# A change to a kernel

A Trainium2 kernel in Tile. Each change is traced through the code before it is run; then its result is given, and at the end why.

## The inputs

From the reference program:

~~~python
kernel_name = 'mk_conv_attn_hybrid_d2_conv_nchw128_a59702'
def setup_inputs(seed: int = 0):
    np.random.seed(seed)
    _w = jnp.asarray
    def _rec_inputs():
        import jax
        import jax.numpy as jnp
        _gk = jax.random.key(seed)
        x = -0.0006537 + 1.001 * jax.random.normal(jax.random.fold_in(_gk, 1), (8, 128, 48, 48), jnp.float32)
        return x
    x = _rec_inputs()
    def _L0_conv_setup():
        import jax, jax.numpy as jnp
        import numpy as np
        EMB = 16
        def _pos_table(side_len, d=EMB):
            pe = np.array([[p / np.power(10000.0, 2 * (j // 2) / d) for j in range(d)] if p != 0 else np.zeros(d) for p in range(side_len)])
            pe[1:, 0::2] = np.sin(pe[1:, 0::2])
            pe[1:, 1::2] = np.cos(pe[1:, 1::2])
            return jnp.asarray(pe, dtype=jnp.float32)
        def _pos_embeddings(side_len, d=EMB):
            t = _pos_table(side_len, d).reshape(d, side_len)
            px = jnp.broadcast_to(t[:, :, None], (d, side_len, side_len))
            py = jnp.broadcast_to(t[:, None, :], (d, side_len, side_len))
            return jnp.concatenate([px, py], axis=0)
        key = jax.random.key(seed)
        ks = jax.random.split(key, 7)
        B, C, S = (8, 128, 48)
        K = V = 128
        Cin = C + 2 * EMB
        sc = 0.02
        return {'x': jax.random.normal(ks[0], (B, C, S, S), dtype=jnp.float32), 'Wq': jax.random.normal(ks[1], (K, Cin), dtype=jnp.float32) * sc, 'bq': jax.random.normal(ks[2], (K,), dtype=jnp.float32) * sc, 'Wk': jax.random.normal(ks[3], (K, Cin), dtype=jnp.float32) * sc, 'bk': jax.random.normal(ks[4], (K,), dtype=jnp.float32) * sc, 'Wv': jax.random.normal(ks[5], (V, Cin), dtype=jnp.float32) * sc, 'bv': jax.random.normal(ks[6], (V,), dtype=jnp.float32) * sc}
    _L0_conv_all = _L0_conv_setup()
    _L0_conv_in = {k: v for k, v in _L0_conv_all.items() if k in ('Wq', 'bq', 'Wk', 'bk', 'Wv', 'bv', )}
    del _L0_conv_all
    def _L1_attn_setup():
        import jax, jax.numpy as jnp
        import numpy as np
        TEMPERATURE = 1.0
        key = jax.random.key(seed)
        x = jax.random.normal(key, (4, 4096, 128), dtype=jnp.float32)
        return {'x': x}
    _L1_attn_all = _L1_attn_setup()
    _L1_attn_in = {k: v for k, v in _L1_attn_all.items() if k in ()}
    del _L1_attn_all
    def _L1_ffn_setup():
        import jax, jax.numpy as jnp
        import numpy as np
        BN_EPS = 1e-05
        key = jax.random.key(seed)
        k1, k2, k3 = jax.random.split(key, 3)
        B, T, I, H = (64, 2048, 128, 128)
        x = jax.random.normal(k1, (B, T, I), dtype=jnp.float32)
        W = jax.random.normal(k2, (H, I), dtype=jnp.float32) * (1.0 / np.sqrt(I))
        V = jnp.linalg.qr(jax.random.normal(k3, (H, H), dtype=jnp.float32))[0]
        gamma = jnp.ones((H,), dtype=jnp.float32)
        beta = jnp.zeros((H,), dtype=jnp.float32)
        return {'x': x, 'W': W, 'V': V, 'gamma': gamma, 'beta': beta}
    _L1_ffn_all = _L1_ffn_setup()
    _L1_ffn_in = {k: v for k, v in _L1_ffn_all.items() if k in ('W', 'V', 'gamma', 'beta', )}
    del _L1_ffn_all
    return {
        "x": x,
        "L0_conv_Wq": _L0_conv_in["Wq"],
        "L0_conv_bq": _L0_conv_in["bq"],
        "L0_conv_Wk": _L0_conv_in["Wk"],
        "L0_conv_bk": _L0_conv_in["bk"],
        "L0_conv_Wv": _L0_conv_in["Wv"],
        "L0_conv_bv": _L0_conv_in["bv"],
        "L1_ffn_W": _L1_ffn_in["W"],
        "L1_ffn_V": _L1_ffn_in["V"],
        "L1_ffn_gamma": _L1_ffn_in["gamma"],
        "L1_ffn_beta": _L1_ffn_in["beta"],
    }
~~~

## The kernel

This version passes the check below. Parts that the changes do not touch are left out, as marked.

~~~python
import math
from collections import deque
from contextlib import ExitStack
from functools import partial
import numpy as np
import concourse.bass as bass
import concourse.tile as tile
from concourse import mybir
from concourse.bass import ds, ts
from concourse.masks import make_identity
from concourse._compat import with_exitstack
F32 = mybir.dt.float32
# ... lines 13 to 16 left out
DRAM = bass.MemoryType.DRAM
# ... lines 18 to 37 left out
    py = np.broadcast_to(t[:, None, :], (EMB, side, side))
# ... lines 39 to 41 left out
def general_path(ctx: ExitStack, tc: tile.TileContext, x, wq, bq, wk, bk, wv, bv, w_ffn, v_ffn, gamma, beta, pe, out):
    nc = tc.nc
    B, C, H, W = x.shape
    N = H * W
    P = 128
# ... lines 47 to 49 left out
    QC = 384
    NQ = N // QC
    QB = QC // P
# ... lines 53 to 55 left out
    dpool = ctx.enter_context(tc.tile_pool(name="dram", bufs=1, space=DRAM))
    xs = cpool.tile([P, N, B], F32, tag="xs", name="xs")
    t2_d = dpool.tile([P, B, N], F32, tag="t2_d", name="t2_d")
# ... lines 59 to 77 left out
    with ExitStack() as actx:
        apool = actx.enter_context(tc.tile_pool(name="aconst", bufs=1))
        big = actx.enter_context(tc.tile_pool(name="big", bufs=1))
        big2 = actx.enter_context(tc.tile_pool(name="big2", bufs=2))
# ... lines 82 to 96 left out
        def load_x(b):
            xbuf[b] = big2.tile([P, N], F32, tag="x", name=f"x_{b}")
            for h in range(2):
                nc.sync.dma_start(xbuf[b][:, ts(h, N // 2)], x_v[b, :, ts(h, N // 2)])
# ... lines 101 to 140 left out
        tp = psum_t("tp_ffn")
# ... lines 142 to 151 left out
        def group_norm(b):
            xt = xbuf[b]
            c = {}
            def part1():
                st = small.tile([P, NQ, 6], F32, tag="gn_st", name=f"gn_st_{b}")
                for j in range(NQ):
                    nc.vector.bn_stats(st[:, j, :], xt[:, ts(j, QC)])
# ... lines 159 to 205 left out
        def causal_attention(b, q, k, vT):
            xt = xbuf[b]
            xhT = big.tile([P, NB, P], F32, tag="xhT", name=f"xhT_{b}")
            xh = big2.tile([P, N], F32, tag="xhat", name=f"xh_{b}")
# ... lines 210 to 212 left out
            def scores(i):
# ... lines 214 to 216 left out
                for j, (m0, n) in enumerate(chunks(i)):
                    s = psum_s(f"s_{b}_{i}_{j}") if j < 4 else psum_o(f"s_{b}_{i}_{j}")
                    nc.tensor.matmul(s[:, :n], q[:, ts(i, P)], k[:, ds(m0, n)], start=True, stop=True)
# ... lines 220 to 240 left out
            def attend(i, ps, cs):
# ... lines 242 to 251 left out
                def product(j, pT):
                    m0, n = ch[j]
                    for m in range(0, n, P):
                        blk = (m0 + m) // P
                        nc.tensor.matmul(o[:, 0:P], pT[:, ds(m, P)], vT[:, ts(blk, P)], start=(blk == 0), stop=(blk == i))
# ... lines 257 to 274 left out
            def tail(i, on):
                c = {}
                def residual():
                    tp = psum_t(f"tr_{b}_{i}")
                    nc.tensor.transpose(tp[:, 0:P], on, ident)
                    nc.vector.tensor_add(xt[:, ts(i, P)], xt[:, ts(i, P)], tp[:, 0:P])
                def tokens():
                    tp = psum_t(f"tt_{b}_{i}")
                    nc.tensor.transpose(tp[:, 0:P], xt[:, ts(i, P)], ident)
# ... lines 284 to 293 left out
                def back():
                    tp = psum_t(f"tb_{b}_{i}")
                    nc.tensor.transpose(tp[:, 0:P], xhT[:, i, :], ident)
                    nc.scalar.copy(xh[:, ts(i, P)], tp[:, 0:P])
                    done[0] += 1
                return [residual, tokens, normed, back]
# ... lines 300 to 312 left out
            return xhT, xh, done
        def full_attention(b, xhT, xh, done):
            xt = xbuf[b]
            LAG = 2
            def tail(j, o, acc):
                c = {}
                cols = ts(j, QC)
                def residual():
# ... lines 321 to 326 left out
                    nc.gpsimd.tensor_add(t2, r, xt[:, cols])
                    nc.sync.dma_start(t2_d[:, b, cols], t2)
                    c["t2"] = t2
                def tokens():
                    tp = psum_t(f"t2t_{b}_{j}")
                    for g in range(QB):
                        nc.tensor.transpose(tp[:, ts(g, P)], c["t2"][:, ts(g, P)], ident)
# ... lines 334 to 336 left out
                    for g in range(QB):
                        st = small.tile([P, 6], F32, tag="st2", name=f"st2_{b}_{j}_{g}")
                        nc.vector.bn_stats(st, x2[:, ts(g, P)])
# ... lines 340 to 343 left out
                def normed():
                    x2 = c["x2"]
                    for g in range(QB):
                        nc.vector.tensor_scalar(
                            x2[:, ts(g, P)], x2[:, ts(g, P)], c["mv"][:, g, 0:1], c["rs"][:, g : g + 1], ALU.subtract, ALU.mult
                        )
                def back():
                    tp = psum_t(f"t2b_{b}_{j}")
                    for g in range(QB):
                        nc.tensor.transpose(tp[:, ts(g, P)], c["x2"][:, ts(g, P)], ident)
                    nc.scalar.copy(xs[:, cols, b], tp[:, :QC])
                def statistics():
                    tp = psum_t(f"wx_{b}_{j}")
                    nc.tensor.matmul(tp[:, :QC], w1T, xs[:, cols, b], start=True, stop=True)
                    nc.vector.bn_stats(stats[:, b * NQ + j, :], tp[:, :QC])
                return [residual, tokens, normed, back, statistics]
            for j in range(NQ):
# ... lines 361 to 363 left out
                for m in range(NB + LAG):
                    if m < NB:
# ... lines 366 to 368 left out
                        nc.tensor.matmul(s[:, :QC], xh[:, ts(m, P)], xh[:, ts(j, QC)], start=True, stop=True)
# ... lines 370 to 394 left out
    with ExitStack() as rctx:
# ... lines 396 to 400 left out
        def load_t2(j):
            t2buf[j] = rp.tile([P, B, TS], F32, tag="t2r", name=f"t2r_{j}")
            nc.sync.dma_start(t2buf[j], t2_d[:, :, ts(j, TS)])
# ... lines 404 to 424 left out
        def inputs(j):
            z = ps_z.tile([P, TZ, B], F32, tag="z", name=f"z_{j}")
            nc.tensor.matmul(z, waT, xs[:, ts(j, TZ), :], start=True, stop=False)
# ... lines 428 to 458 left out
class Stream:
    HOP = 0.15
    def __init__(self):
        self.now, self.chains = 0.0, []
        self.free = {"DVE": 0.0, "ACT": 0.0, "POOL": 0.0}
# ... lines 464 to 474 left out
    def add(self, steps, after=0.0):
# ... lines 476 to 483 left out
        end = self.spend(cost, chain.at) if cost else max(self.now, chain.at)
# ... lines 485 to 487 left out
        for _ in range(2):
# ... lines 489 to 500 left out
def fast_path(ctx: ExitStack, tc: tile.TileContext, x, pe, w_ffn, out, x_tok, w_qkv, w_pos, v_t, gamma_beta, flag):
    nc = tc.nc
    B, C, H, W = x.shape
    N = H * W
    P = 128
# ... lines 506 to 508 left out
    QC = 384
    NQ = N // QC
    QB = QC // P
# ... lines 512 to 515 left out
    dpool = ctx.enter_context(tc.tile_pool(name="dram", bufs=1, space=DRAM))
# ... lines 517 to 520 left out
    t2_d = dpool.tile([P, B, N], F32, tag="t2_d", name="t2_d")
    LM = LS - 4
    t2l_d = dpool.tile([P, LS - LM, B, SG], F32, tag="t2l_d", name="t2l_d")
    t2s_d = dpool.tile([P, SEG_GROUPS - 1, B, LS, SG], F32, tag="t2s_d", name="t2s_d")
    posb_d = dpool.tile([P, NQ, 3, QC], F32, tag="posb_d", name="posb_d")
    SQ = 32
    R = P // SQ
# ... lines 528 to 544 left out
    with ExitStack() as actx:
# ... lines 546 to 565 left out
        def chunk_tile(tag, name, holder=None, steps=0, bufs=2):
            if holder is not None:
                before = holders.setdefault(tag, deque([({}, 0)] * bufs))
                old, n = before.popleft()
                before.append((holder, steps))
                if "chain" in old:
                    st.advance(old["chain"], n)
            return (work if bufs == 2 else work1).tile([P, QC], F32, tag=tag, name=name)
# ... lines 574 to 576 left out
        def load_x(b, pieces=2):
            xbuf[b] = big.tile([P, N], F32, tag="x", name=f"x_{b}")
            for h in range(pieces):
                nc.sync.dma_start(xbuf[b][:, ts(h, N // pieces)], x_v[b, :, ts(h, N // pieces)])
# ... lines 581 to 616 left out
        same = apool.tile([P, R, SQ], F32, tag="same", name="same")
        nc.gpsimd.memset(same, 0.0)
        for r in range(1 - R, R):
            nc.gpsimd.affine_select(
                out=same, in_=same, compare_op=ALU.not_equal, fill=1.0, base=r * SQ, pattern=[[0, R], [-1, SQ]], channel_multiplier=1
            )
        mine = apool.tile([P, NQ - 1, R, QB], F32, tag="mine", name="mine")
        nc.gpsimd.memset(mine, 1.0)
        nc.gpsimd.affine_select(
            out=mine, in_=mine, compare_op=ALU.is_ge, fill=0.0, base=0, pattern=[[0, NQ - 1], [-SQ, R], [0, QB]], channel_multiplier=1
        )
        nc.gpsimd.affine_select(
            out=mine, in_=mine, compare_op=ALU.is_ge, fill=0.0, base=SQ - 1, pattern=[[0, NQ - 1], [SQ, R], [0, QB]], channel_multiplier=-1
        )
        roots = [apool.tile([P, SQ], F32, tag=f"roots_{i}", name=f"roots_{i}") for i in range(2)]
        roots_t = [apool.tile([P, SQ], F32, tag=f"roots_t_{i}", name=f"roots_t_{i}") for i in range(2)]
        for r in roots:
            nc.gpsimd.memset(r, 0.0)
        CAUSAL_FAR, FULL_FAR = True, False
# ... lines 636 to 640 left out
        def group_norm(b):
            xt = xbuf[b]
            c = {}
            def part1():
                gs = small2.tile([P, NQ, 6], F32, tag="gn_st", name=f"gn_st_{b}")
                for j in range(NQ):
                    nc.vector.bn_stats(gs[:, j, :], xt[:, ts(j, QC)])
# ... lines 648 to 667 left out
            return [(part1, 0.0, [("DVE", 3.6)]), (part2, 0.15, [("DVE", 0.6)]), (part3, 0.15, [("DVE", 0.15), ("POOL", 0.9)])]
        keys, vals, queries, largest, projected = {}, {}, {}, {}, {}
        pos, pos_loads, made = {}, {}, {}
        def positions(n, j):
# ... lines 672 to 676 left out
            pe_c = pe_sb[n // (NQ // 2)][: NPE + 1, ts(n % (NQ // 2), QC)]
# ... lines 678 to 683 left out
            nc.scalar.copy(made[n][:, j, :], ps[:, :QC])
            if j == 2:
                nc.sync.dma_start(posb_d[:, n], made[n])
        def load_positions(b, n):
# ... lines 688 to 692 left out
            if b < B:
                pos_loads[b, n] = st.add([(f, 0.0, [])], st.free["DVE"] - st.now)
        def project(b, n):
            cols = ts(n, QC)
            c = {}
            def normed():
# ... lines 699 to 708 left out
                c["xn"] = chunk_tile("xn", f"xn_{b}_{n}", c, 4)
                nc.vector.tensor_scalar(c["xn"], xbuf[b][:, cols], mg, rs, ALU.subtract, ALU.mult)
            def part(j):
                def f():
                    xn = c["xn"]
                    ps = psum_s(f"pj_{b}_{n}_{j}")
                    if j < 2:
                        nc.tensor.matmul(ps[:, :QC], wT[:, j, :], xn, start=True, stop=True)
                    else:
                        for m in range(0, QC, P):
                            nc.tensor.matmul(ps[:, ds(m, P)], xn[:, ds(m, P)], wT[:, j, :], start=True, stop=True)
                    z = chunk_tile("z", f"z_{b}_{n}_{j}")
                    nc.vector.tensor_add(z, ps[:, :QC], c["pb"][:, j, :])
                    if j == 0:
                        queries[b, n] = qp.tile([P, QC], F32, tag="q", name=f"q_{b}_{n}")
                    dst = (queries[b, n], keys[b][:, cols], vals[b][:, cols])[j]
                    nc.vector.scalar_tensor_tensor(dst, z, 0.01, z, ALU.mult, ALU.max)
                    c[j] = dst
                    if j == 2:
                        for i in range(2):
                            nc.vector.tensor_reduce(
                                largest[b][:, i, n : n + 1], c[i], AX.X, ALU.max, apply_absolute_value=True
                            )
                        load_positions(*divmod(b * NQ + n + 2, NQ))
                        if n + 1 < EARLY:
                            project(b, n + 1)
                        if n == NQ - 1 and b + 1 < B:
                            st.add([(partial(load_x, b + 1), 0.0, [])], 5.0)
                return f
            steps = [(normed, 0.0, [("DVE", 0.75)])]
            steps += [(part(j), QC * US, [("DVE", 0.0 if j < 2 else 4.5)]) for j in range(3)]
            c["chain"] = projected[b, n] = st.add(steps)
        def bounds(b):
            qk = small2.tile([P, 2], F32, tag="qk", name=f"qk_{b}")
            nc.vector.tensor_reduce(qk, largest[b], AX.X, ALU.max)
            nc.vector.tensor_mul(bound[:, b : b + 1], qk[:, 0:1], qk[:, 1:2])
        def moments(y, name, tag):
            mv = small.tile([P, QB, 2], F32, tag=f"mv_{tag}", name=f"mv_{name}")
            for g in range(QB):
                s6 = small.tile([P, 6], F32, tag=f"st_{tag}", name=f"st_{name}_{g}")
                nc.vector.bn_stats(s6, y[:, ts(g, P)])
                nc.vector.bn_aggr(mv[:, g, :], s6)
            ve = small.tile([P, QB], F32, tag=f"ve_{tag}", name=f"ve_{name}")
            nc.vector.tensor_scalar_add(ve, mv[:, :, 1], 1e-5)
            return mv, ve
        def root(ve, name, tag):
            rs = small.tile([P, QB], F32, tag=f"rs_{tag}", name=f"rs_{name}")
            nc.gpsimd.tensor_tensor(rs, ve, mhalf, ALU.pow)
            return rs
        def normalize(dst, y, mv, rs):
            for g in range(QB):
                nc.vector.tensor_scalar(dst[:, ts(g, P)], y[:, ts(g, P)], mv[:, g, 0:1], rs[:, g : g + 1], ALU.subtract, ALU.mult)
        def transposed(src, name):
            tp = psum_t(name)
            for g in range(QB):
                nc.tensor.transpose(tp[:, ts(g, P)], src[:, ts(g, P)], ident)
            return tp
        def turned_back(src, name):
            tp = psum_t(name)
            out_ap = tp[:, :QC].rearrange("p (a g r) -> p g a r", a=R, g=QB)
            for g in range(QB):
                nc.tensor.transpose(out_ap[:, g], src[:, ts(g, P)], ident)
            return tp
        def turn_result(o, name, holder, blocks_first):
            ot = chunk_tile("o", f"ot_{name}", holder, 1)
            dst, src = ot.rearrange("p (a g c) -> p a g c", a=R, g=QB), o[:, :QC]
            if blocks_first:
                dst, src = dst.rearrange("p a g c -> p g a c"), src.rearrange("p (g a r) -> p g a r", a=R, g=QB)
            else:
                src = src.rearrange("p (a g r) -> p a g r", a=R, g=QB)
            nc.vector.transpose(dst, src)
            return ot
        def token_major(holder, ot, name, tag, steps):
            d = dpool.tile([P, QC], F32, tag=f"o_{tag}", name=f"o_d_{name}")
            def store():
                nc.sync.dma_start(d, ot)
            def load():
                holder["o"] = to = chunk_tile(tag, f"to_{name}", holder, steps, bufs=1)
                src = d.rearrange("(k r) (a f) -> a r k f", r=SQ, a=R)
                for r in range(R):
                    nc.sync.dma_start(to[ts(r, SQ)].rearrange("r (k f) -> r k f", k=R), src[r])
            return [(store, 0.0, [("", 5.0)]), (load, 0.0, [("", 5.0)])]
        def block_of(to, g):
            return to.rearrange("p (k g c) -> p g k c", g=QB, c=SQ)[:, g]
        def by_block(tile_ap):
            return tile_ap.rearrange("p (g a r) -> p a g r", a=R, g=QB)
# ... lines 795 to 800 stand in the diff
            @staticmethod
            def items():
                chunks = []
                for j in range(NQ):
                    others, own = list(range(QB * j)), list(range(QB * j, QB * (j + 1)))
                    chunks.append(others[:QB] + own + others[QB:])
                return listed(chunks)
            @staticmethod
            def offset(j, m):
                return max(0, m - QB * j) * P
            def begin(self, j, m, first):
                b = self.b
                if first:
                    st.finish(projected[b, j])
                    if j + EARLY < NQ:
                        project(b, j + EARLY)
                    if j == NQ - 1:
                        bounds(b)
                off = self.offset(j, m)
                s = psum_s(f"s_{b}_{j}_{m}")
                nc.tensor.matmul(s[:, off:QC], keys[b][:, ts(m, P)], queries[b, j][:, off:], start=True, stop=True)
                p = pp.tile([P, QC], F32, tag="p", name=f"p_{b}_{j}_{m}")
                nc.scalar.activation(p[:, off:], s[:, off:QC], AF.Exp, scale=SCALE)
                ops = [("ACT", 0.16 + (QC - off) * 0.00085)]
                if m >= QB * j:
                    nc.gpsimd.tensor_mul(p[:, off : off + P], p[:, off : off + P], triu)
                    ops.append(("POOL", 0.5))
                return p, st.then(st.spend((QC - off) * US), ops)
            def product(self, j, m, o, p, ready, first, last):
                b, off = self.b, self.offset(j, m)
                nc.tensor.matmul(o[:, off:QC], vals[b][:, ts(m, P)], p[:, off:], start=first, stop=last)
                st.spend((QC - off) * US, ready)
                if first:
                    self.sums[j] = (p, None)
                    return
                if self.sums[j][1] is None:
                    self.whose[j] = {}
                    a = chunk_tile("acc", f"acc_{b}_{j}", self.whose[j], 2 if CAUSAL_FAR and j < NQ - 1 else 1)
                    if off:
                        nc.vector.tensor_copy(a[:, :off], self.sums[j][0][:, :off])
                    nc.vector.tensor_add(a[:, off:], self.sums[j][0][:, off:], p[:, off:])
                    self.sums[j] = (None, a)
                else:
                    a = self.sums[j][1]
                    nc.vector.tensor_add(a[:, off:], a[:, off:], p[:, off:])
                st.then(ready, [("DVE", 0.15 + (QC - off) * 0.00105)])
            def after(self, j, o):
                b = self.b
                cols = ts(j, QC)
                acc = self.sums.pop(j)[1]
                c = self.whose.pop(j)
                far = CAUSAL_FAR and j < NQ - 1
                if far:
                    ot = turn_result(o, f"c_{b}_{j}", c, False)
                    at = st.then(st.now, [("DVE", 0.57)])
                    through = token_major(c, ot, f"c_{b}_{j}", "toc", 5)
                else:
                    o_sb = chunk_tile("o", f"oc_{b}_{j}", c, 3)
                    nc.scalar.copy(by_block(o_sb), o[:, :QC].rearrange("p (a g r) -> p a g r", a=R, g=QB))
                    at = st.then(st.now, [("ACT", 0.5)])
                    through = []
# ... lines 862 to 868 stand in the diff
                def sums():
                    tp = psum_t(f"dn_{b}_{j}")
                    k = R * QB
                    nc.tensor.matmul(tp[:, :k], same.rearrange("p a c -> p (a c)"), c["parts"], start=True, stop=True)
                    own = small.tile([P, R, QB], F32, tag="ownc", name=f"ownc_{b}_{j}")
                    nc.vector.tensor_mul(own.rearrange("p a g -> p (a g)"), tp[:, :k], mine[:, 0].rearrange("p a g -> p (a g)"))
                    ri = small.tile([P, QB], F32, tag="ric", name=f"ric_{b}_{j}")
                    nc.vector.tensor_reduce(ri, own.rearrange("p a g -> p g a"), AX.X, ALU.add)
                    nc.vector.reciprocal(ri, ri)
                    c["ri"] = ri
                def residual():
                    to = None if far else transposed(o_sb, f"oc_t_{b}_{j}")
                    for g in range(QB):
                        yg = y[:, ts(g, P)]
                        if far:
                            yg = yg.rearrange("p (k c) -> p k c", k=R)
                        nc.vector.scalar_tensor_tensor(
                            yg, block_of(c["o"], g) if far else to[:, ts(g, P)], c["ri"][:, g : g + 1], yg, ALU.mult, ALU.add
                        )
                    t1_tok[b, j] = y
                    c["mv"], c["ve"] = moments(y, f"c{b}_{j}", "l1")
                def rooted():
                    c["rs"] = root(c["ve"], f"c{b}_{j}", "l1")
                def normed():
                    if j == 0:
                        x_hat[b] = (
                            big.tile([P, NB, P], F32, tag="xhT", name=f"xhT_{b}"), big.tile([P, N], F32, tag="xh", name=f"xh_{b}")
                        )
                    c["y"] = x_hat[b][0][:, QB * j : QB * (j + 1), :].rearrange("p g c -> p (g c)")
# ... lines 898 to 904 stand in the diff
                    *through[1:],
                    (sums, 0.15, [("DVE", 0.55)]),
# ... lines 907 to 913 stand in the diff
            def __init__(self, b):
                self.b = b
                self.tsum, self.tiles, self.stored, self.loaded = {}, {}, {}, {}
                self.pairs = [(i, j) for j in range(NQ) for i in range(j)]
                self.used, self.to_store = 0, deque()
            @staticmethod
            def items():
                chunks = []
                for j in range(NQ):
                    behind = list(range(j + 1, NQ))
                    ahead = [("direct", QB * n + g) for n in ([0] + behind if j == 0 else behind + [j]) for g in range(QB)]
                    turn = [("turned", i, g) for i in range(j) for g in range(QB)]
                    both = [((k + 0.5) / len(ahead), w) for k, w in enumerate(ahead)]
                    both += [((k + 0.5) / len(turn), w) for k, w in enumerate(turn)]
                    chunks.append([w for _, w in sorted(both, key=lambda e: e[0])])
                return listed(chunks)
            def load(self):
                i, j = self.pairs[len(self.loaded)]
                d, _ = self.stored[i, j]
                g = gpool.tile([P, R, QB, QB, SQ], F32, tag="g", name=f"g_{self.b}_{i}_{j}")
                for r in range(R):
                    nc.sync.dma_start(
                        g[ts(r, SQ)].rearrange("c a j m r -> c a (j m r)"),
                        d.rearrange("(a c) b f -> b c a f", a=R)[r],
                    )
                self.loaded[i, j] = g
            def store(self):
                j, n, t, at = self.to_store.popleft()
                d = dpool.tile([P, R, QB * QB * SQ], F32, tag=f"e_{j}_{n}", name=f"e_{self.b}_{j}_{n}")
                nc.sync.dma_start(d, t.rearrange("p b j m r -> p b (j m r)"))
                self.stored[j, n] = d, max(at, st.now)
            def prefetch(self):
                while self.to_store and self.to_store[0][3] <= st.now:
                    self.store()
                n = len(self.loaded)
                if n < len(self.pairs) and n < self.used + 3 and self.pairs[n] in self.stored:
                    if self.stored[self.pairs[n]][1] + 6.0 <= st.now:
                        self.load()
            def turned(self, j, m, p, ready):
                b = self.b
                n, g = divmod(m, QB)
                if g == 0:
                    if len(self.to_store) > 1:
                        self.store()
                    self.tiles[n] = tpool.tile([P, R, QB, QB, SQ], F32, tag="t", name=f"t_{b}_{j}_{n}")
                t = self.tiles[n]
                nc.vector.transpose(
                    t[:, :, :, g, :].rearrange("p b j r -> p j b r"), p.rearrange("p (j b r) -> p j b r", j=QB, b=R)
                )
                at = st.then(ready, [("DVE", 0.57)])
                if g == QB - 1:
                    self.to_store.append((j, n, t, at))
                    if j not in self.tsum:
                        self.tsum[j] = small2.tile([P, NQ - 1, R * QB], F32, tag="tsum", name=f"tsum_{b}_{j}")
                    nc.vector.tensor_reduce(
                        self.tsum[j][:, n - j - 1, :], t.rearrange("p b j m r -> p (b j) (m r)"), AX.X, ALU.add
                    )
                    st.then(at, [("DVE", 1.35)])
                    del self.tiles[n]
            def begin(self, j, what, first):
                b = self.b
                if first and j == 0:
                    self.rows = small2.tile([P, NB, NQ], F32, tag="rows", name=f"rows_{b}")
                if j == 0:
                    st.finish(normed_chunks[b, what[1] // QB])
                if first and b + 1 < B:
                    if j == 1:
                        norm_chain[b + 1] = st.add(group_norm(b + 1))
                    if j == NQ - 2:
                        st.finish(norm_chain[b + 1])
                        project(b + 1, 0)
                self.prefetch()
                if what[0] == "turned":
                    i, g = what[1:]
                    while (i, j) not in self.loaded:
                        while self.pairs[len(self.loaded)] not in self.stored:
                            self.store()
# ... lines 991 to 999 stand in the diff
            def product(self, j, what, o, p, ready, first, last):
                xhT = x_hat[self.b][0]
                if what[0] == "turned":
                    i, g = what[1:]
                    out_ap = o[:, :QC].rearrange("p (m a r) -> p m a r", m=QB, a=R)
                    nc.tensor.matmul(out_ap, xhT[:, QB * i + g, :], p, start=first, stop=last)
                    if g == QB - 1:
                        self.used += 1
                else:
                    nc.tensor.matmul(o[:, :QC], xhT[:, what[1], :], p, start=first, stop=last)
                    st.then(ready, [("ACT", 0.2)])
                    if what[1] // QB > j:
                        self.turned(j, what[1], p, ready)
                st.spend(QC * US, ready)
            def after(self, j, o):
                b, rows, tsum = self.b, self.rows, self.tsum
                cols = ts(j, QC)
                c = {}
                last = b == B - 1 and j >= NQ - 2
                far = FULL_FAR and not (b == B - 1 and j >= NQ - 3)
                if far:
                    ot = turn_result(o, f"f_{b}_{j}", c, True)
                    at = st.then(st.now, [("DVE", 0.57)])
                    through = token_major(c, ot, f"f_{b}_{j}", "tof", 4)
                else:
                    o_sb = chunk_tile("o", f"of_{b}_{j}", c, 2)
                    nc.scalar.copy(o_sb, o[:, :QC])
                    at = st.then(st.now, [("ACT", 0.5)])
                    through = []
                F = len(through)
                def sums():
                    dn = small2.tile([P, QB], F32, tag="dn", name=f"dn_{b}_{j}")
                    nc.vector.tensor_reduce(dn, rows[:, QB * j : QB * (j + 1), : j + 1], AX.X, ALU.add)
                    n = NQ - 1 - j
                    if n:
                        tp = psum_t(f"ts_{b}_{j}")
                        k = n * R * QB
                        nc.tensor.matmul(
                            tp[:, :k], same.rearrange("p a c -> p (a c)"), tsum[j][:, :n, :].rearrange("p n k -> p (n k)"),
                            start=True, stop=True,
                        )
                        own = small2.tile([P, NQ - 1, R, QB], F32, tag="own", name=f"own_{b}_{j}")
                        nc.vector.tensor_mul(
                            own[:, :n].rearrange("p n a g -> p (n a g)"), tp[:, :k], mine[:, :n].rearrange("p n a g -> p (n a g)")
                        )
                        more = small2.tile([P, QB], F32, tag="more", name=f"more_{b}_{j}")
                        nc.vector.tensor_reduce(more, own[:, :n].rearrange("p n a g -> p g (n a)"), AX.X, ALU.add)
                        nc.vector.tensor_add(dn, dn, more)
                    ri = small.tile([P, QB], F32, tag="ri", name=f"ri_{b}_{j}")
                    nc.vector.reciprocal(ri, dn)
                    c["ri"] = ri
                def residual():
                    tp = None if far else transposed(o_sb, f"of_t_{b}_{j}")
                    t2 = chunk_tile("t2", f"t2_{b}_{j}", c, 5 if last else 2 + F, bufs=1)
                    for g in range(QB):
                        aps = t2[:, ts(g, P)], t1_tok[b, j][:, ts(g, P)]
                        if far:
                            aps = [i.rearrange("p (k c) -> p k c", k=R) for i in aps]
                        nc.vector.scalar_tensor_tensor(
                            aps[0], block_of(c["o"], g) if far else tp[:, ts(g, P)], c["ri"][:, g : g + 1], aps[1], ALU.mult, ALU.add
                        )
                    c["t2"] = t2
                    c["mv"], c["ve"] = moments(t2, f"f{b}_{j}", "l2")
                    if not last:
                        c["tt"] = chunk_tile("turn", f"tt_{b}_{j}", c, 5 + F, bufs=1)
                        nc.vector.transpose(
                            c["tt"].rearrange("p (k g r) -> p g k r", k=R, g=QB), t2.rearrange("p (g k c) -> p g k c", g=QB, k=R)
                        )
                def rooted():
                    c["rs"] = roots[j % 2]
                    nc.gpsimd.tensor_tensor(c["rs"][:, :QB], c["ve"], mhalf, ALU.pow)
                    if b == B - 1 and j == NQ - 1:
                        idle(psum_s("idle_last"), 14)
                def turn_root():
                    nc.vector.transpose(roots_t[j % 2], c["rs"])
                def spread():
                    c["rs_d"] = dpool.tile([1, QC], F32, tag=f"rs_{j % 2}", name=f"rs_{b}_{j}")
                    d = c["rs_d"].rearrange("o (a g r) -> (o g) a r", a=R, g=QB)
                    for g in range(QB):
                        nc.sync.dma_start(d[g], roots_t[j % 2][g :: SQ])
                    d = t2_d[:, b, cols].rearrange("(k c) (a f) -> a c k f", c=SQ, a=R)
                    for r in range(R):
                        nc.sync.dma_start(d[r], c["tt"][ts(r, SQ)].rearrange("c (k f) -> c k f", k=R))
                def fetch():
                    c["t2x"] = chunk_tile("t2x", f"t2x_{b}_{j}", c, 7 + F, bufs=1)
                    nc.sync.dma_start(c["t2x"], t2_d[:, b, cols])
                    c["scale"] = chunk_tile("scale", f"scale_{b}_{j}", c, 8 + F, bufs=1)
                    nc.sync.dma_start(c["scale"], c["rs_d"][0].partition_broadcast(P))
# ... lines 1088 to 1094 left out
                def stored():
                    store()
                    nc.scalar.copy(wx[:, :, b, ts(j, SJ)], c["scale"].rearrange("p (s l) -> p l s", l=LS))
                def normed():
                    c["x2"] = chunk_tile("t2x", f"x2_{b}_{j}", c, 6, bufs=1)
                    normalize(c["x2"], c["t2"], c["mv"], c["rs"])
                before = self.before.get("chain")
                def keep(t2x):
# ... lines 1103 to 1107 left out
                    nc.scalar.copy(self.t2c[:, :, ts(k, SJ)], t2x.rearrange("p (s l) -> p l s", l=LS))
# ... lines 1109 to 1117 left out
                def back():
                    tp = turned_back(c["x2"], f"tx_{b}_{j}")
                    c["xc"] = chunk_tile("scale", f"xc_{b}_{j}", c, 7, bufs=1)
                    nc.scalar.copy(c["xc"], tp[:, :QC])
                def statistics():
# ... lines 1123 to 1127 left out
                    nc.scalar.copy(wx[:, :, b, ts(j, SJ)], tp[:, :QC].rearrange("p (s l) -> p l s", l=LS))
# ... lines 1129 to 1131 left out
                if last:
                    steps = [
                        (keep_last, 0.35, [("ACT", 0.85)]),
                        (normed, 0.0, [("DVE", 1.1)]),
                        (back, 0.35, [("ACT", 0.5)]),
                        (statistics, QC * US, [("DVE", 0.55), ("ACT", 0.85)]),
                    ]
                else:
                    steps = [
                        (turn_root, 0.0, [("DVE", 0.15)]),
                        (spread, 0.0, [("", 10.0)]),
                        (fetch, 0.0, [("", 9.0)]),
                        (product, QC * US, [("DVE", 1.0)]),
                        (stored, 0.0, [("ACT", 0.85)]),
                    ]
                c["chain"] = self.before["chain"] = st.add([
                    *through,
                    (sums, 0.15, [("DVE", 0.8)]),
                    (residual, 0.0 if far else 0.35, [("DVE", 3.2)]),
                    (rooted, 0.0, [("POOL", 0.9)]),
                    *steps,
                ], max(at, st.free["DVE"]) + 0.2 - st.now)
        norm_chain = {}
        st.add([(ffn_weights, 0.3, [("DVE", 0.5)])], 30.0)
# ... lines 1156 to 1324 left out
def kernel(**inputs):
# ... lines 1326 to 1335 left out
    B, C, H, W = shape
# ... lines 1337 to 1354 left out
~~~

## The check

Each version is built for the chip and then run in the instruction-level simulator with its race detector on. The run must end, and the outputs must be finite and agree with the reference within bounds. A version can fail by a data race, a semaphore race, a deadlock, NaN or inf, wrong values, a read of memory that it has not written, or a refusal by the build. The simulator fills memory that was never written with NaN and refuses most reads of bytes that still belong to an earlier tile. Tile gives a tile its slot at its first write; tiles of one tag take their slots in the order in which the code first writes them, while other ready work may be reordered; a deadlock over slots is found when the kernel is built.

## Change 1, to the kernel above

~~~diff
--- before.py
+++ after.py
@@ -795,6 +795,10 @@
         def listed(chunks):
             return [(j, w, i == 0, i == len(ws) - 1) for j, ws in enumerate(chunks) for i, w in enumerate(ws)]
         t1_tok, x_hat, normed_chunks = {}, {}, {}
+        def xh_chunk(b, j):
+            return x_hat[b][1][:, ts(j, QC)].rearrange("p (a g c) -> p g a c", a=R, g=QB)
+        def xh_block(b, m):
+            return xh_chunk(b, m // QB)[:, m % QB]
         class Causal:
             def __init__(self, b):
                 self.b, self.sums, self.whose = b, {}, {}
@@ -862,7 +866,7 @@
                 y = t1p.tile([P, QC], F32, tag="t1t", name=f"t1t_{b}_{j}")
                 nc.sync.dma_start(y, x_tok[b, j])
                 def turn():
-                    ta = chunk_tile("ta", f"ta_{b}_{j}", bufs=1)
+                    ta = chunk_tile("ta", f"ta_{b}_{j}", {}, bufs=1)
                     nc.vector.transpose(ta, acc)
                     c["parts"] = small.tile([P, R * QB], F32, tag="parts", name=f"parts_{b}_{j}")
                     nc.vector.tensor_reduce(c["parts"], ta.rearrange("p (k c) -> p k c", c=SQ), AX.X, ALU.add)
@@ -898,7 +902,27 @@
                     normalize(c["y"], t1_tok[b, j], c["mv"], c["rs"])
                 def back():
                     tp = transposed(c["y"], f"tb_{b}_{j}")
-                    nc.scalar.copy(x_hat[b][1][:, cols], tp[:, :QC])
+                    nc.scalar.copy(xh_chunk(b, j), tp[:, :QC].rearrange("p (g a c) -> p g a c", g=QB, a=R))
+                def squares():
+                    c["ty"] = chunk_tile("ta", f"ty_{b}_{j}", c, 8, bufs=1)
+                    nc.vector.transpose(
+                        c["ty"].rearrange("p (k g c) -> p g k c", k=R, g=QB), c["y"].rearrange("p (g k c) -> p g k c", g=QB, k=R)
+                    )
+                def put():
+                    c["xh_d"] = dpool.tile([P, QC], F32, tag="xh_d", name=f"xh_d_{b}_{j}")
+                    nc.sync.dma_start(c["xh_d"], c["ty"])
+                def fetch():
+                    d = c["xh_d"].rearrange("(a i) (k f) -> k i a f", a=R, k=R)
+                    for k in range(R):
+                        nc.sync.dma_start(x_hat[b][1][ts(k, SQ), cols].rearrange("i (a f) -> i a f", a=R), d[k])
+                if far:
+                    backs = [
+                        (squares, 0.0, [("DVE", 0.6)]),
+                        (put, 0.0, [("", 5.0)]),
+                        (fetch, 0.0, [("", 5.0)]),
+                    ]
+                else:
+                    backs = [(back, 0.35, [("ACT", 0.5)])]
                 c["chain"] = normed_chunks[b, j] = st.add([
                     *through[:1],
                     (turn, 0.0, [("DVE", 1.05)]),
@@ -907,7 +931,7 @@
                     (residual, 0.0 if far else 0.35, [("DVE", 2.6)]),
                     (rooted, 0.0, [("POOL", 0.9)]),
                     (normed, 0.0, [("DVE", 1.1)]),
-                    (back, 0.35, [("ACT", 0.5)]),
+                    *backs,
                 ], max(at, st.free["DVE"]) + 0.2 - st.now)
         class Full:
             before = {}
@@ -991,9 +1015,8 @@
                         self.load()
                     return self.loaded[i, j][:, :, g, :, :].rearrange("p a m r -> p m a r"), 0.0
                 m = what[1]
-                xh = x_hat[b][1]
                 s = psum_s(f"s1_{b}_{j}_{m}")
-                nc.tensor.matmul(s[:, :QC], xh[:, ts(m, P)], xh[:, ts(j, QC)], start=True, stop=True)
+                nc.tensor.matmul(s[:, :QC], xh_block(b, m), xh_chunk(b, j), start=True, stop=True)
                 p = pp.tile([P, QC], F32, tag="p", name=f"p1_{b}_{j}_{m}")
                 nc.scalar.activation(p, s[:, :QC], AF.Exp, bias=shift, accum_out=self.rows[:, m, j : j + 1])
                 return p, st.then(st.spend(QC * US), [("ACT", 0.58)])
~~~

### Trace

1. The hunks in order.
 - Hunk 1 adds `xh_chunk` and `xh_block`, views of tile `xh` in which each 384-column chunk is laid out `(a g c)`, with a=4, g=3, c=32.
 - Hunk 2 gives `ta` an empty holder, which enters tag "ta" (one buffer, `work1`) into `holders`.
 - Hunk 3 rewrites `back` for the new layout. It adds `squares` (tile `ty`, tag "ta", steps 8), `put` (DRAM tag "xh_d", pool with bufs=1) and `fetch` (four DMAs into `xh`), used where `far`.
 - Hunk 4 puts `*backs` at the end of the chain.
 - Hunk 5 changes both operands of the Full score matmul to the new views.

2. Sizes: N = 48*48 = 2304, QC = 384, NQ = 6, QB = 3, NB = 18, R = 4, SQ = 32. `CAUSAL_FAR` is True, so chunks j = 0..4 take the far branch and j = 5 takes `back`.

3. Does the far branch write the layout that `xh_chunk` reads? `y` holds at row 32a+c', column 128g+32k+i, the channel 32k+i of token 32a+c' in block g. `normalize` keeps that order in `c["y"]`. In `squares` each 32x32 block is turned in place in its row group, so `ty[32a+i, 96k+32g+c]` is channel 32k+i of token 32a+c in block g.
 `put` copies this unchanged. `d = c["xh_d"].rearrange("(a i) (k f) -> k i a f", a=R, k=R)` gives `d[k][i,a,f]` = row 32a+i, column 96k+f. It lands at partition 32k+i, column 96a+f, with f = 32g+c. Channel is the partition and the column is 96a+32g+c: exactly `(a g c)`. For k=3, i=31, a=0, f=95 the value is channel 127, block 2, token 31, which is right.

4. The last chunk, j=5: `transposed` leaves channel by 128g+32a+c. Both sides of the copy are viewed as `p g a c`, so the column written is 96a+32g+c. ScalarE reads PSUM and writes SBUF in fp32, which is legal.

5. The readers. `xh_block(b, m)` is `[128, 4, 32]` with steps 96 and 1, so its columns run over tokens 32a+c in natural order; for m=17 it is chunk 5, block 2. `xh_chunk(b, j)` is `[128, 3, 4, 32]`, walked g, a, c, which is the old column order. So `s` has the old meaning and `p`, `rows`, `turned` and `product` need no change. The old `xh` alias is removed and the printed remainder of that method does not use it. A user of `x_hat[b][1]` in an omitted line cannot be seen.

6. Are these matmul operands accepted? The moving operand has 384 elements and the output 384 fp32, 1536 bytes in one bank. Dim 0 alone walks partitions, as the Trainium skill on SBUF requires, and the stationary operand covers 128 columns. The output `s[:, :QC]` is written as 2-D against a 4-D moving operand. The turned product reshapes its output to match its 4-D operand, which raises the question of a shape check in the builder. Against that, `turned_back` transposes a 2-D slice into a 3-D output `out_ap[:, g]`. The element counts agree here; the risk is small but not closed by a printed line.

7. Is the fetched data ordered before its reads? `begin` runs `st.finish(normed_chunks[b, what[1] // QB])` at j==0, before the matmul is traced. `[0] + behind` covers all six chunks, so every fetch is traced before any reader of its columns. Tile then makes the semaphores from the DRAM tile and the SBUF tile: put after squares, fetch after put, matmul after the four fetches. The fetches write partitions 0-31, 32-63, 64-95 and 96-127, all 384 columns, so no byte remains NaN.

8. Holder count of `ty`. The far chain is store 1, turn 2, load 3, sums 4, residual 5, rooted 6, normed 7, squares 8, put 9, fetch 10. Elsewhere the number is the last reading step: "toc" has 5, which is residual; `xc` has 7, which is statistics. `ty` is read by `put`, step 9, but the count is 8. When the next `ta` is requested, `st.advance(old["chain"], 8)` finds step 8 already traced, so the call forces nothing, and the code of `turn` in chunk j+1 may precede `put` of chunk j.

9. Does that one-short count cause a fault? The release of `ty(j)` depends on all of its accessors, wherever traced, so the DVE write of `ta(j+1)` waits for `put(j)`. A race or a stale read is thereby excluded. A deadlock needs `put(j)` to depend on `ta(j+1)`. `put(j)` needs `squares(j)`, traced before `ta(j+1)`. `fetch(j-1)` needs `put(j-1)` and the slot of `xh`, freed by the score matmuls of batch b-1.
 None of these needs `turn` of chunk j+1. `put(j)` is on the SP queue and can likely run ahead of the blocked DVE write. The slip costs time and likely closes no cycle.

10. Could tag order alone close one? Suppose the code order is ta(j), ta(j+1), ty(j). `ta(j+1)` is freed by its `tensor_reduce` in the same step, and its input `acc` comes from products already traced. `ty(j)` then takes the slot and is freed by `put(j)`. Each wait points backward, or to a put whose own waits point backward.

11. The xh_d tiles: by its data `fetch(j)` depends only on `put(j)`, and beside it on the `xh` slot. The chain of waits likely ends there.

12. The empty holder in `turn`: `{}` has no "chain", so the next request skips `advance`. With holder `c`, `c["chain"]` is set when `st.add` returns, before step 8 runs unless the omitted scheduler runs steps inside `add`; `"chain" in old` guards that case too.

13. Legality of the new instructions. The `squares` views have three free dims, the same form as the `tt` transpose in Full. The DMAs have contiguous runs of 96 elements, 384 bytes, and step partitions in dim 0 only; the Trainium skill on DMA warns against later dims that step partitions, and the destination `i a f` does not. Neither SBUF tags nor PSUM tags grow; each `xh_d` tile takes 196,608 bytes of DRAM.

14. Weighing: layout, ordering and coverage agree. The riskiest new access is the `ty` slot with a count one short, closed by the release that waits for `put`. What remains is a builder objection to the 4-D operands or an unseen slot cycle. The forecast is a pass.

Verdict before the run: it passes the check (chance of passing: 75 in 100).

### Result

The version was refused by the build.

~~~text
AssertionError: matmul: the stationary operand (lhsT) lowers to [[2304, 128], [96, 4], [1, 32]], which must be a [K, M] pattern with exactly one free dimension (got 3 dims including the partition dim); slice or rearrange lhsT so its free dims merge (the compiler back end: "RHS AP can only have one free dimension")
  line 1375, in kernel: conv_attn_hybrid_kernel(tc, args, laid)
  line 1340, in conv_attn_hybrid_kernel: fast_path(tc, x, pe, w_ffn, out, *laid, flag)
  line 1208, in fast_path: ready[n] = part.begin(j, what, first)
  line 1019, in begin: nc.tensor.matmul(s[:, :QC], xh_block(b, m), xh_chunk(b, j), start=True, stop=True)
~~~

## Trying a fix

The message rejects the score matmul in `begin`, line 1019: 2304 is the row step over 128 partitions, and `[96, 4], [1, 32]` are the two free dimensions where `lhsT` may have one. `xh_block` takes block g from the change's `(a g c)` layout: token 32a+c stands at column 96a+32g+c, so a steps 96 past 32 contiguous columns and cannot merge with c. Step 6 counted the columns, not the dimensions. A repair that keeps one matmul per block must put each block's 128 tokens on one step. The old `(g a c)` columns do so for both operands, so `fetch` splits its 96-element runs by g, and `back` copies straight. The DVE turn and DRAM round trip stay. The other slip, `ty`'s 8 in step 8, becomes 9, since `put` reads it.

~~~diff
--- before.py
+++ after.py
@@ -797,7 +797,7 @@
         t1_tok, x_hat, normed_chunks = {}, {}, {}
         def xh_chunk(b, j):
-            return x_hat[b][1][:, ts(j, QC)].rearrange("p (a g c) -> p g a c", a=R, g=QB)
+            return x_hat[b][1][:, ts(j, QC)]
         def xh_block(b, m):
-            return xh_chunk(b, m // QB)[:, m % QB]
+            return x_hat[b][1][:, ts(m, P)]
         class Causal:
             def __init__(self, b):
@@ -903,7 +903,7 @@
                 def back():
                     tp = transposed(c["y"], f"tb_{b}_{j}")
-                    nc.scalar.copy(xh_chunk(b, j), tp[:, :QC].rearrange("p (g a c) -> p g a c", g=QB, a=R))
+                    nc.scalar.copy(xh_chunk(b, j), tp[:, :QC])
                 def squares():
-                    c["ty"] = chunk_tile("ta", f"ty_{b}_{j}", c, 8, bufs=1)
+                    c["ty"] = chunk_tile("ta", f"ty_{b}_{j}", c, 9, bufs=1)
                     nc.vector.transpose(
                         c["ty"].rearrange("p (k g c) -> p g k c", k=R, g=QB), c["y"].rearrange("p (g k c) -> p g k c", g=QB, k=R)
@@ -915,5 +915,9 @@
                     d = c["xh_d"].rearrange("(a i) (k f) -> k i a f", a=R, k=R)
                     for k in range(R):
-                        nc.sync.dma_start(x_hat[b][1][ts(k, SQ), cols].rearrange("i (a f) -> i a f", a=R), d[k])
+                        for g in range(QB):
+                            nc.sync.dma_start(
+                                x_hat[b][1][ts(k, SQ), ts(QB * j + g, P)].rearrange("i (a c) -> i a c", a=R),
+                                d[k, :, :, ts(g, SQ)],
+                            )
                 if far:
                     backs = [
~~~

Both score operands become plain column slices, with 128 and 384 contiguous columns, so the stationary has one free dimension. Channel 32k+i of token 32a+c lands at column 128g+32a+c. Twelve DMAs of 32 by 4 by 32 elements cover the chunk, and no tile grows. The refusal came before any later build step, so a slot cycle or a fault in `squares` may still be hidden; the count of 9 only traces `put` earlier. A pass is likely. Chance of passing: 84 in 100.

The patched version passed the check.

The run confirms that `(g a c)` columns satisfy the build and that the new `fetch` fills them correctly in simulation; it was not run on a chip. The patch cures the fault. It gives up the `(a g c)` layout of `xh` and the 384-byte runs, now 128 bytes in twelve DMAs, but keeps the far route through DRAM. The count of 9 was not run alone, so its need is unproven; what the count makes the code do rests on `st.advance`, whose lines are left out.

## Why change 1 failed

The case is decided by the rule that the message itself states: a matmul's lhsT must be a [K, M] pattern with exactly one free dimension. The message objects to lhsT alone. Before the change the same matmul took `xh[:, ts(m, P)]`, a contiguous slice whose columns form one free dimension, and that protected it.

On a chip. The build refuses this version, so no program exists and nothing reaches a chip.

The trace in hindsight. Step 6 went wrong. Step 5 had already written the operand as "`[128, 4, 32]` with steps 96 and 1", yet step 6 accepted it because "Dim 0 alone walks partitions" and "the stationary operand covers 128 columns". It let the stationary side have several free dimensions, and then turned its doubt on the output's shape.

The printed calls gave the contrast: 4-D patterns appear as moving operand and output in the turned `product`, whose lhsT is `xhT[:, QB * i + g, :]`. Even the contiguous `same` is flattened with `"p a c -> p (a c)"` before it serves as lhsT. That pattern of use pointed to a limit, though the text of the rule is in the message.

Step 13 checked the new transposes and DMAs but not this matmul. Step 14 then ranked the `ty` slot as the riskiest new access and kept a doubt about "the 4-D operands", while the refused operand was the 3-D stationary one. The count for `ty` that step 8 found one short is 9 in the patched version; the refusal came at another line and does not show that 8 was a fault. The layout arithmetic of steps 3 to 5 holds.

To carry over. When a change gives a matmul a new lhsT view, write out its step and count pairs and check that the free dimensions merge into one; a moving operand with several free dimensions is no evidence for the stationary one.
